# Last batch: odd states' C-weighting moved from the Pool engine to the Vector engine through a PSUM bank, with the turn banks and semaphore counts reworked

A Trainium2 kernel in raw Bass, reviewed for correctness before it was run.

## The reference

~~~python
import numpy as np
import jax
import jax.numpy as jnp
def _softmax(x, axis=-1):
    return jax.nn.softmax(x, axis=axis)
def _gelu(x):
    return jax.nn.gelu(x, approximate=True)
def _silu(x):
    return jax.nn.silu(x)
def _sigmoid(x):
    return jax.nn.sigmoid(x)
def _layernorm(x, axis=-1, eps=1e-05):
    m = jnp.mean(x, axis=axis, keepdims=True)
    v = jnp.var(x, axis=axis, keepdims=True)
    return (x - m) / jnp.sqrt(v + eps)
def _scatter_add(tgt, idx, src, axis=0):
    return tgt.at[idx].add(src)
def _segment_sum(src, seg, n):
    return jax.ops.segment_sum(src, seg, n)
kernel_name = 'mk_decoder_postln_d1_seqx_r8_18f8ac'
def setup_inputs(seed: int=0):
    np.random.seed(seed)
    _w = jnp.asarray
    def _rec_inputs():
        import jax
        import jax.numpy as jnp
        _rk = jax.random.key(seed)
        x = 2.818e-05 + 1 * jax.random.normal(jax.random.fold_in(_rk, 1), (4, 256, 256), jnp.float32)
        _lenS = 256 - jax.random.randint(jax.random.fold_in(_rk, 7), (4,), 0, max(1, 256 // 4) + 1, jnp.int32)
        _lenS2 = 256 - jax.random.randint(jax.random.fold_in(_rk, 8), (4,), 0, max(1, 256 // 4) + 1, jnp.int32)
        _ctx_1024P = jax.random.normal(jax.random.fold_in(_rk, 11), (4, 16, 128), jnp.float32)
        _ctx_1024c = jax.random.dirichlet(jax.random.fold_in(_rk, 511), 0.3 * jnp.ones((16,), jnp.float32), (4, 256))
        _ctx_1024t = jnp.einsum('bsk,bkd->bsd', _ctx_1024c, _ctx_1024P)
        _ctx_1024t = _ctx_1024t * jax.lax.rsqrt(jnp.mean(jnp.square(_ctx_1024t)) + 1e-12) * 0.953939
        ctx_1024 = 7.22013e-05 + 1.00017 * (_ctx_1024t + 0.3 * jax.random.normal(jax.random.fold_in(_rk, 611), (4, 256, 128), jnp.float32))
        return (x, ctx_1024)
    x, ctx_1024 = _rec_inputs()
    def _L0_attn_setup():
        import jax, jax.numpy as jnp
        import numpy as np
        HIDDEN = 256
        HEADS = 32
        HEAD_DIM = HIDDEN // HEADS
        MAX_POS = 64
        TABLE = 2 * MAX_POS - 1
        def _rel_bias(rel_pos, seq_len):
            pos = jnp.arange(seq_len)
            rel = pos[None, :] - pos[:, None] + (MAX_POS - 1)
            rel = jnp.clip(rel, 0, TABLE - 1)
            return rel_pos[rel].mean(axis=-1)
        key = jax.random.key(seed)
        k = jax.random.split(key, 6)
        B, S = (16, 64)
        return {'hidden_states': jax.random.normal(k[0], (B, S, HIDDEN), dtype=jnp.float32), 'wq': jax.random.normal(k[1], (HIDDEN, HIDDEN), dtype=jnp.float32) * 0.02, 'wk': jax.random.normal(k[2], (HIDDEN, HIDDEN), dtype=jnp.float32) * 0.02, 'wv': jax.random.normal(k[3], (HIDDEN, HIDDEN), dtype=jnp.float32) * 0.02, 'wo': jax.random.normal(k[4], (HIDDEN, HIDDEN), dtype=jnp.float32) * 0.02, 'rel_pos': jax.random.normal(k[5], (TABLE, HEAD_DIM), dtype=jnp.float32)}
    _L0_attn_all = _L0_attn_setup()
    _L0_attn_in = {k: v for k, v in _L0_attn_all.items() if k in ('wq', 'wk', 'wv', 'wo', 'rel_pos')}
    del _L0_attn_all
    def _L0_xattn_setup():
        import jax, jax.numpy as jnp
        import numpy as np
        B_, L_, D_MODEL = (4, 256, 128)
        D_STATE, D_CONV, EXPAND = (16, 4, 2)
        D_INNER = EXPAND * D_MODEL
        DT_RANK = (D_MODEL + 15) // 16
        def silu(x):
            return x * jax.nn.sigmoid(x)
        key = jax.random.key(seed)
        ks = jax.random.split(key, 10)
        f32 = jnp.float32
        hidden_states = jax.random.normal(ks[0], (B_, L_, D_MODEL), dtype=f32)
        z = jax.random.normal(ks[1], (B_, D_INNER, L_), dtype=f32)
        in_proj_w = jax.random.normal(ks[2], (D_INNER, D_MODEL), dtype=f32) * 0.02
        conv_w = jax.random.normal(ks[3], (D_INNER, 1, D_CONV), dtype=f32) * 0.1
        conv_b = jax.random.normal(ks[4], (D_INNER,), dtype=f32) * 0.02
        x_proj_w = jax.random.normal(ks[5], (DT_RANK + 2 * D_STATE, D_INNER), dtype=f32) * 0.02
        dt_proj_w = jax.random.uniform(ks[6], (D_INNER, DT_RANK), dtype=f32, minval=-DT_RANK ** (-0.5), maxval=DT_RANK ** (-0.5))
        dt = jnp.exp(jax.random.uniform(ks[7], (D_INNER,), dtype=f32, minval=np.log(0.001), maxval=np.log(0.1)))
        dt_proj_b = jnp.log(jnp.expm1(dt))
        A_log = jnp.log(jnp.broadcast_to(jnp.arange(1, D_STATE + 1, dtype=f32), (D_INNER, D_STATE)))
        D = jnp.ones((D_INNER,), f32)
        return {'hidden_states': hidden_states, 'z': z, 'in_proj_w': in_proj_w, 'conv_w': conv_w, 'conv_b': conv_b, 'x_proj_w': x_proj_w, 'dt_proj_w': dt_proj_w, 'dt_proj_b': dt_proj_b, 'A_log': A_log, 'D': D}
    _L0_xattn_all = _L0_xattn_setup()
    _L0_xattn_in = {k: v for k, v in _L0_xattn_all.items() if k in ('in_proj_w', 'conv_w', 'conv_b', 'x_proj_w', 'dt_proj_w', 'dt_proj_b', 'A_log', 'D')}
    del _L0_xattn_all
    def _L0_ffn_setup():
        import jax, jax.numpy as jnp
        import numpy as np
        D_MODEL = 256
        D_FF = 1024
        N_EXPERTS = 4
        B, S = (2, 256)
        key = jax.random.key(seed)
        ks = jax.random.split(key, 6)
        scale = 0.02
        return {'hidden_states': jax.random.normal(ks[0], (B, S, D_MODEL), dtype=jnp.float32), 'Wr': jax.random.normal(ks[1], (D_MODEL, N_EXPERTS), dtype=jnp.float32) * scale, 'br': jnp.zeros((N_EXPERTS,), dtype=jnp.float32), 'Wg': jax.random.normal(ks[2], (N_EXPERTS, D_MODEL, D_FF), dtype=jnp.float32) * scale, 'Wu': jax.random.normal(ks[3], (N_EXPERTS, D_MODEL, D_FF), dtype=jnp.float32) * scale, 'Wd': jax.random.normal(ks[4], (N_EXPERTS, D_FF, D_MODEL), dtype=jnp.float32) * scale}
    _L0_ffn_all = _L0_ffn_setup()
    _L0_ffn_in = {k: v for k, v in _L0_ffn_all.items() if k in ('Wr', 'br', 'Wg', 'Wu', 'Wd')}
    del _L0_ffn_all
    return {'x': x, 'ctx_1024': ctx_1024, 'L0_attn_wq': _L0_attn_in['wq'], 'L0_attn_wk': _L0_attn_in['wk'], 'L0_attn_wv': _L0_attn_in['wv'], 'L0_attn_wo': _L0_attn_in['wo'], 'L0_attn_rel_pos': _L0_attn_in['rel_pos'], 'L0_xattn_in_proj_w': _L0_xattn_in['in_proj_w'], 'L0_xattn_conv_w': _L0_xattn_in['conv_w'], 'L0_xattn_conv_b': _L0_xattn_in['conv_b'], 'L0_xattn_x_proj_w': _L0_xattn_in['x_proj_w'], 'L0_xattn_dt_proj_w': _L0_xattn_in['dt_proj_w'], 'L0_xattn_dt_proj_b': _L0_xattn_in['dt_proj_b'], 'L0_xattn_A_log': _L0_xattn_in['A_log'], 'L0_xattn_D': _L0_xattn_in['D'], 'L0_ffn_Wr': _L0_ffn_in['Wr'], 'L0_ffn_br': _L0_ffn_in['br'], 'L0_ffn_Wg': _L0_ffn_in['Wg'], 'L0_ffn_Wu': _L0_ffn_in['Wu'], 'L0_ffn_Wd': _L0_ffn_in['Wd']}
def reference(x, ctx_1024, L0_attn_wq, L0_attn_wk, L0_attn_wv, L0_attn_wo, L0_attn_rel_pos, L0_xattn_in_proj_w, L0_xattn_conv_w, L0_xattn_conv_b, L0_xattn_x_proj_w, L0_xattn_dt_proj_w, L0_xattn_dt_proj_b, L0_xattn_A_log, L0_xattn_D, L0_ffn_Wr, L0_ffn_br, L0_ffn_Wg, L0_ffn_Wu, L0_ffn_Wd):
    import jax
    import jax.numpy as jnp
    def _L0_attn_ref(hidden_states, wq, wk, wv, wo, rel_pos):
        import jax, jax.numpy as jnp
        import numpy as np
        HIDDEN = 256
        HEADS = 32
        HEAD_DIM = HIDDEN // HEADS
        MAX_POS = 64
        TABLE = 2 * MAX_POS - 1
        def _rel_bias(rel_pos, seq_len):
            pos = jnp.arange(seq_len)
            rel = pos[None, :] - pos[:, None] + (MAX_POS - 1)
            rel = jnp.clip(rel, 0, TABLE - 1)
            return rel_pos[rel].mean(axis=-1)
        B, S, _ = hidden_states.shape
        scale = jnp.sqrt(jnp.float32(HEAD_DIM))
        q = (hidden_states @ wq.T).reshape(B, S, HEADS, HEAD_DIM).transpose(0, 2, 1, 3)
        k = (hidden_states @ wk.T).reshape(B, S, HEADS, HEAD_DIM).transpose(0, 2, 1, 3)
        v = (hidden_states @ wv.T).reshape(B, S, HEADS, HEAD_DIM).transpose(0, 2, 1, 3)
        scores = jnp.einsum('bhqd,bhkd->bhqk', q, k) / scale
        scores = scores + _rel_bias(rel_pos, S)[None, None]
        attn = jax.nn.softmax(scores, axis=-1)
        ctx = jnp.einsum('bhqk,bhkd->bhqd', attn, v)
        ctx = ctx.transpose(0, 2, 1, 3).reshape(B, S, HIDDEN)
        return ctx @ wo.T
    def _L0_xattn_ref(hidden_states, z, in_proj_w, conv_w, conv_b, x_proj_w, dt_proj_w, dt_proj_b, A_log, D):
        import jax, jax.numpy as jnp
        import numpy as np
        B_, L_, D_MODEL = (4, 256, 128)
        D_STATE, D_CONV, EXPAND = (16, 4, 2)
        D_INNER = EXPAND * D_MODEL
        DT_RANK = (D_MODEL + 15) // 16
        def silu(x):
            return x * jax.nn.sigmoid(x)
        Bsz, L, _ = hidden_states.shape
        d_inner, _, d_conv = conv_w.shape
        dt_rank = dt_proj_w.shape[1]
        d_state = A_log.shape[1]
        x = jnp.einsum('bld,ed->bel', hidden_states, in_proj_w)
        xc = jax.lax.conv_general_dilated(x, conv_w, window_strides=(1,), padding=[(d_conv - 1, 0)], feature_group_count=d_inner, dimension_numbers=('NCH', 'OIH', 'NCH'))
        x = silu(xc + conv_b[None, :, None])
        x_dbl = jnp.einsum('bdl,ed->bel', x, x_proj_w)
        dt_low, Bm, Cm = jnp.split(x_dbl, [dt_rank, dt_rank + d_state], axis=1)
        dt = jnp.einsum('brl,dr->bdl', dt_low, dt_proj_w)
        dt = jax.nn.softplus(dt + dt_proj_b[None, :, None])
        A = -jnp.exp(A_log)
        dt_t = jnp.moveaxis(dt, -1, 0)
        B_t = jnp.moveaxis(Bm, -1, 0)
        C_t = jnp.moveaxis(Cm, -1, 0)
        u_t = jnp.moveaxis(x, -1, 0)
        def step(state, inp):
            d, b, c, u = inp
            dA = jnp.exp(d[..., None] * A)
            state = state * dA + (d * u)[..., None] * b[:, None, :]
            y = jnp.einsum('bdn,bn->bd', state, c)
            return (state, y)
        state0 = jnp.zeros((Bsz, d_inner, d_state), x.dtype)
        _, ys = jax.lax.scan(step, state0, (dt_t, B_t, C_t, u_t))
        y = jnp.moveaxis(ys, 0, 2)
        y = y + D[None, :, None] * x
        y = y * silu(z)
        return jnp.swapaxes(y, 1, 2)
    def _L0_ffn_ref(hidden_states, Wr, br, Wg, Wu, Wd):
        import jax, jax.numpy as jnp
        import numpy as np
        D_MODEL = 256
        D_FF = 1024
        N_EXPERTS = 4
        B, S = (2, 256)
        b, s, d = hidden_states.shape
        x = hidden_states.reshape(-1, d)
        logits = x @ Wr + br
        probs = jax.nn.softmax(logits, axis=-1)
        top_w, top_idx = jax.lax.top_k(probs, 1)
        g = jnp.einsum('td,edf->tef', x, Wg)
        u = jnp.einsum('td,edf->tef', x, Wu)
        h = jax.nn.silu(g) * u
        y = jnp.einsum('tef,efd->ted', h, Wd)
        sel = jnp.take_along_axis(y, top_idx[:, :, None], axis=1)[:, 0]
        out = sel * top_w
        return out.reshape(b, s, d)
    x = _layernorm(x + _L0_attn_ref(x, L0_attn_wq, L0_attn_wk, L0_attn_wv, L0_attn_wo, L0_attn_rel_pos), axis=-1)
    x = _layernorm(x + _L0_xattn_ref(ctx_1024, x, L0_xattn_in_proj_w, L0_xattn_conv_w, L0_xattn_conv_b, L0_xattn_x_proj_w, L0_xattn_dt_proj_w, L0_xattn_dt_proj_b, L0_xattn_A_log, L0_xattn_D), axis=-1)
    x = _layernorm(x + _L0_ffn_ref(x, L0_ffn_Wr, L0_ffn_br, L0_ffn_Wg, L0_ffn_Wu, L0_ffn_Wd), axis=-1)
    return x
_drawn_inputs = setup_inputs
def setup_inputs(seed=0):
    import zlib
    import numpy as np
    out = dict(_drawn_inputs(seed))
    spreads = {'L0_xattn_D': (1.0, 0.6), 'L0_ffn_br': (0.0, 0.8)}
    factors = {'ctx_1024': 4.282,
     'L0_attn_wq': 8.0,
     'L0_attn_wk': 8.0,
     'L0_attn_wv': 8.0,
     'L0_attn_wo': 8.0,
     'L0_attn_rel_pos': 8.0,
     'L0_xattn_in_proj_w': 4.298,
     'L0_xattn_conv_w': 4.486,
     'L0_xattn_conv_b': 8.0,
     'L0_xattn_x_proj_w': 8.0,
     'L0_xattn_dt_proj_w': 8.0,
     'L0_xattn_dt_proj_b': 8.0,
     'L0_xattn_A_log': 8.0,
     'L0_ffn_Wr': 5.705,
     'L0_ffn_Wg': 4.805,
     'L0_ffn_Wu': 4.727,
     'L0_ffn_Wd': 4.749}
    for name, (base, spread) in spreads.items():
        noise = np.random.default_rng([zlib.crc32(name.encode()), seed]).standard_normal(out[name].shape)
        drawn = base * np.exp(spread * noise) if base else spread * noise
        out[name] = jnp.asarray(drawn.astype(out[name].dtype))
    for name, factor in factors.items():
        out[name] = (out[name] * factor).astype(out[name].dtype)
    return out
~~~

## The kernel before

This version passed the check below.

Parts that the change does not touch are left out, as marked.

~~~python
from contextlib import ExitStack
import concourse.bass as bass
from concourse import mybir
F32 = mybir.dt.float32
BF16 = mybir.dt.bfloat16
F16 = mybir.dt.float16
I32 = mybir.dt.int32
U32 = mybir.dt.uint32
ALU = mybir.AluOpType
ACT = mybir.ActivationFunctionType
AX = mybir.AxisListType
P = 128
XR = 40
BATCH, SEQ, DM = 4, 256, 256
TOK = BATCH * SEQ
TT = TOK // P
KT = DM // P
HEADS, DH = 32, 8
HALF = 512
DC = 128
STATES, TAPS, RANK = 16, 4, 8
PAD = TAPS - 1
PB = PAD + SEQ
TABLE = 127
ROWS = 6 * DH
QUADS = HEADS // 4
VW = DH + 1
SPREAD = 2 * SEQ - 1
QB = P // 2
EXPERTS, DFF = 4, 1024
FT = DFF // P
SLOTS = TT + EXPERTS - 1
EPS = 1e-5
KEEP_WARM = 60
BC_RING = 4
LOG1P = [0.99999994, -0.499994934, 0.333190948, -0.24842976, 0.191059828, -0.136631951, 0.0782253519,
         -0.0295048691, 0.00523260189]
RSQRT_SEED = 0x5F3759DF
FAR = 2048
def decoder_layer(nc, x, ctx_in, wq, wk, wv, wo, rel_pos, in_proj_w, conv_w, conv_b, x_proj_w, dt_proj_w,
                  dt_proj_b, A_log, D, Wr, br, Wg, Wu, Wd, out):
    with ExitStack() as stack:
        def sb(name, shape, dt=F32):
            return stack.enter_context(nc.sbuf_tensor(name, shape, dt))
        def sem(name):
            return stack.enter_context(nc.semaphore(name))
        def dram(name, shape, dt):
            return nc.dram_tensor(name, shape, dt, kind="Internal").ap()
        diag_d = dram("diag_d", (1, SPREAD), F32)
        qp_d = dram("qp_d", (HEADS, 3, DH, TOK), BF16)
        kp_d = dram("kp_d", (HEADS, 6, DH, TOK), BF16)
        bc_d = dram("bc_d", (BATCH, STATES, 2, SEQ), F32)
        x2_d = dram("x2_d", (TOK, DM), F32)
        xres = sb("xres", [P, TT, DM])
# ... lines 55 to 70 left out
        ARENA = 41 * 1024
        arena = sb("arena", [P, ARENA])
        top = [0]
        def carve(cols, *shape, dt=F32, rows=P):
# ... lines 75 to 81 left out
            if len(shape) == 3:
                a = a.rearrange("p (a b c) -> p a b c", a=shape[0], b=shape[1])
            return a
        stacks = [carve(HEADS // 2 * SEQ // 2, HEADS // 2, SEQ, dt=BF16) for _ in range(4)]
        qst, kst = stacks[0::2], stacks[1::2]
# ... lines 87 to 93 left out
        rcp = carve(16)
        acol = carve(KT * STATES, KT, STATES)
        lg = carve(TT * EXPERTS, TT, EXPERTS)
        weights_at = stacks_top + 4096 + 4096 + 1024
# ... lines 98 to 108 left out
        tiles_at = top[0]
        hst = [carve(HALF, KT, SEQ) for _ in range(4)]
        dBu = [carve(HALF, KT, SEQ) for _ in range(3)]
        ring_at = top[0]
        bcr = [carve(2 * 2 * SEQ, 2, 2, SEQ) for _ in range(BC_RING)]
        gate_at = weights_end - 3 * KT * SEQ
        assert top[0] <= gate_at and gate_at >= weights_end - FT * DM
# ... lines 116 to 131 left out
        diag = carve(SPREAD + 1, rows=1)
        xpw = carve(DM, rows=RANK + 2 * STATES)
        xpT = carve(KT * XR, KT, XR)
        dtw = carve(KT * RANK, KT, RANK)
# ... lines 136 to 138 left out
        dtb = carve(KT)
        alog = carve(KT * STATES, KT, STATES)
        dcol = carve(KT)
        assert top[0] <= weights_at - 256
# ... lines 143 to 199 left out
        ps = stack.enter_context(nc.psum_tensor("ps", [P, 8, HALF], F32))
        dA = [ps[:, 4 + i, :].rearrange("p (k l) -> p k l", k=KT) for i in range(2)]
        ld_ctx = sem("ld_ctx")
        ld_x = sem("ld_x")
        ld_w = sem("ld_w")
        ld_misc = sem("ld_misc")
        consts = sem("consts")
        pe_fill = sem("pe_fill")
        act_evac = sem("act_evac")
        dve_evac = sem("dve_evac")
        conv_done = sem("conv_done")
        conv_tanh = sem("conv_tanh")
        u_ready = sem("u_ready")
        dbu_ready = sem("dbu_ready")
        dtu_ready = sem("dtu_ready")
        bc_out = sem("bc_out")
        bc_in = [sem(f"bc_in{i}") for i in range(BC_RING)]
        y_out = sem("y_out")
        turned = sem("turned")
        taken = sem("taken")
        row_order = sem("row_order")
        sp_exp = sem("sp_exp")
        hc_ready = sem("hc_ready")
        a_exp = sem("a_exp")
        dt_ready = sem("dt_ready")
        scan_in = sem("scan_in")
        da_ready = sem("da_ready")
        scanned = sem("scanned")
        y_added = sem("y_added")
        dve_mark = sem("dve_mark")
        dve_order = sem("dve_order")
        act_order = sem("act_order")
        pool_order = sem("pool_order")
        part_ready = [[sem(f"part_ready{n}{i}") for i in range(3)] for n in range(2)]
        part_out = sem("part_out")
        diag_ready = sem("diag_ready")
        diag_out = sem("diag_out")
        hank_in = sem("hank_in")
        hank_ready = sem("hank_ready")
        ones_rows = sem("ones_rows")
        stack_in = [[sem(f"stack_in{b}{h}") for h in range(2)] for b in range(2)]
        m_ready = [sem(f"m_ready{h}") for h in range(2)]
# ... lines 242 to 278 left out
        F_CTX, F_INW, F_DTW, F_XIN, F_XT, F_WT, F_Q, F_V, F_LOW, F_DT, F_K = \
            0, 2, 3, 4, 8, 12, 16, 20, 24, 26, 30
        FILLS = 34
        DVE_FILLS = [F_INW] + list(range(F_Q, F_V)) + list(range(F_K, FILLS))
        N_CTX = 9 * 16
        def wait_evac(eng, j):
            if j in DVE_FILLS:
                eng.wait_ge(dve_evac, DVE_FILLS.index(j) + 1)
            else:
                eng.wait_ge(act_evac, j + 1 - sum(i < j for i in DVE_FILLS))
        A_UNITS = {slot: [] for slot in [(0, -2), (0, -1)] + [(b, qd) for b in range(BATCH) for qd in range(QUADS)]}
        for b in range(BATCH):
            for i in range(32):
                if b == 0:
                    slot = (0, (-2, -2, -1, 0, 1)[i // 8 if i < 16 else 2 + (i - 16) // 6])
                else:
                    slot = (b - 1, i // 4 if i < 16 else 4 + (i - 16) // 6)
                A_UNITS[slot].append((b, i // 2 ^ 8 * (b % 2), i % 2))
        for slot in A_UNITS:
            for n, (b, pair, qt) in enumerate(A_UNITS[slot]):
                A_UNITS[slot][n] = (b, pair, qt)
        def half_of(b, turn):
            return turn ^ b % 2
        def quad_of(b, qd):
            return qd ^ 4 * (b % 2)
        def quarter(units, i):
            return units[len(units) * i // 4:len(units) * (i + 1) // 4]
        class Turns:
            def __init__(self):
                self.count, self.last, self.banks = 0, {}, (0, 1)
            def next(self):
                bank = self.banks[self.count % len(self.banks)]
                before = self.last.get(bank, -1)
                self.last[bank] = self.count
                self.count += 1
                return bank, before + 1
        SCALE = float(DH) ** -0.5
        @block.sync
        def _(sp):
            sp.dma_start(ctx_tok, ctx_in.rearrange("b (t p) d -> p (b t) d", p=P)).then_inc(ld_ctx, 16)
            sp.dma_start(inw, in_proj_w.rearrange("(k p) d -> p k d", p=P)).then_inc(ld_ctx, 16)
            sp.dma_start(xpw, x_proj_w).then_inc(ld_ctx, 16)
            sp.dma_start(dtw, dt_proj_w.rearrange("(k p) r -> p k r", p=P)).then_inc(ld_ctx, 16)
            sp.dma_start(cw, conv_w.rearrange("(k p) o t -> p k (o t)", p=P)).then_inc(ld_ctx, 16)
# ... lines 323 to 333 left out
            sp.dma_start(br_s[:, :],
                         br.rearrange("(o e) -> o e", o=1).broadcast_to([P, EXPERTS])).then_inc(ld_misc, 16)
            sp.wait_ge(diag_ready, 1)
            sp.dma_start(diag_d, diag[:, 0:SPREAD]).then_inc(diag_out, 16)
# ... lines 338 to 348 left out
            with nc.allow_non_contiguous_dma(reason="rows of 1 KB"):
                for i in range(2):
                    lo = RANK + STATES * i
                    sp.dma_start(bc_d[:, :, i, :].rearrange("b n l -> n b l"),
                                 xdbl[lo:lo + STATES, :].rearrange("n (b l) -> n b l", b=BATCH)).then_inc(bc_out, 16)
            def store_part(dst, part, at):
                for m in range(KT):
# ... lines 356 to 358 left out
            for i in range(3):
                sp.wait_ge(part_ready[0][i], 4 if i == 0 else 1)
                store_part(qp_d, parts[0][i], (i, 3))
            for i, slots in enumerate(((0, 1, 2), (3, 4), (5,))):
                sp.wait_ge(part_ready[1][i], 4 if i == 0 else 1)
                for c in slots:
                    store_part(kp_d, parts[1][i], (c, 6))
            sp.wait_ge(part_out, 16 * 18)
            def load_stack(b, hh):
                lo, h0 = 64 * hh, hh * HEADS // 2
                done = stack_in[b % 2][hh]
                sp.dma_start(kst[b % 2][lo:lo + ROWS, :, :],
                             bass.AP(tensor=kp_d.tensor, offset=h0 * ROWS * TOK + b * SEQ,
                                     ap=[[TOK, ROWS], [ROWS * TOK, HEADS // 2], [1, SEQ]])).then_inc(done, 16)
                for rows in (24, 16, 8):
                    sp.dma_start(qst[b % 2][lo:lo + rows, :, :],
                                 bass.AP(tensor=qp_d.tensor, offset=h0 * 24 * TOK + b * SEQ,
                                         ap=[[TOK, rows], [24 * TOK, HEADS // 2], [1, SEQ]])).then_inc(done, 16)
                    lo += rows
            def send_max(b, hh):
                sp.wait_ge(m_ready[hh], b + 1)
                sp.dma_start(qst[b % 2][64 * hh + ROWS:64 * hh + ROWS + 1, :, :], negmT[hh]).then_inc(m_in[hh], 16)
            def load_bc(c):
                if c >= BC_RING:
                    sp.wait_ge(hc_ready, 2 * (c - BC_RING) + 2)
                    sp.wait_ge(dbu_ready, 2 * (c - BC_RING) + 2)
                sp.dma_start(bcr[c % BC_RING],
                             bass.AP(tensor=bc_d.tensor, offset=4 * SEQ * c, ap=[[0, P], [1, 4 * SEQ]])
                             ).then_inc(bc_in[c % BC_RING], 16)
            for b in range(2):
                sp.wait_ge(ones_rows, b + 1)
                if b:
                    sp.wait_ge(hank_ready, 1)
                for h in range(2):
                    load_stack(b, half_of(b, h))
                if b == 0:
                    sp.wait_ge(bc_out, 32)
                    sp.wait_ge(pe_fill, FILLS)
                    sp.wait_ge(part_ready[1][2], 1)
                    for c in range(BC_RING):
                        load_bc(c)
            send_max(0, 0)
            sp.wait_ge(scan_in, 1)
# ... lines 402 to 414 left out
            for slot in range(QUADS * BATCH):
                b, qd = slot // QUADS, slot % QUADS
                if slot + BC_RING < QUADS * BATCH:
                    load_bc(slot + BC_RING)
                if slot == 1:
                    send_max(0, 1)
# ... lines 421 to 432 left out
                if qd % 2 == 0 and early:
                    load_gate_up(*early.pop(0))
            sp.wait_ge(y_added, STATES * BATCH)
            for e in range(1, EXPERTS):
                load_gate_up(wu_s, Wu, e)
# ... lines 438 to 445 left out
        def _(pool):
# ... lines 447 to 491 left out
            def over_k(row):
                return row.rearrange("p (o l) -> p o l", o=1).broadcast_to([P, KT, SEQ])
            def inject(m):
                b, c = m // STATES, m // 2
                pool.wait_ge(bc_in[c % BC_RING], 16 * (c // BC_RING + 1))
                if m >= 3:
                    pool.wait_ge(scanned, m - 2)
                g.tensor_tensor(dBu[m % 3], dtu[:, :, b * SEQ:(b + 1) * SEQ], over_k(bcr[c % BC_RING][:, m % 2, 0, :]),
                                ALU.mult).then_inc(dbu_ready, 1)
            def weigh_state(m):
                h = hst[m % 4]
                pool.wait_ge(scanned, m + 1)
                g.tensor_tensor(h, h, over_k(bcr[m // 2 % BC_RING][:, m % 2, 1, :]), ALU.mult).then_inc(hc_ready, 1)
            inject(0)
            inject(1)
# ... lines 507 to 523 left out
                pool.wait_ge(sg_ready, b + 1)
                pool.wait_ge(y_out, b + 1)
                link(g.tensor_tensor(sg, sg, xres[:, 2 * b:2 * b + 2, :], ALU.mult))
                g.tensor_tensor(gated, sg, yT[:, :, b * SEQ:(b + 1) * SEQ], ALU.mult).then_inc(gated_ready, 1)
            for m in range(STATES * BATCH):
                b = m // STATES
                if b and m % STATES == 10:
                    scale_of(b - 1, mean1_ready, rstd1_ready)
                if b and m % STATES == 13:
                    gate(b - 1)
                if b >= 2 and m % STATES == 0:
                    scale_of(b - 2, mean2_ready, rstd2_ready)
                if m == STATES * BATCH - 1:
                    scale_of(BATCH - 2, mean2_ready, rstd2_ready)
                if m == 3 * STATES + 8:
                    routing_constants()
                if m + 2 < STATES * BATCH:
                    inject(m + 2)
                weigh_state(m)
            def gather(s):
                g.indirect_dma_start(out=rows_s[:, s, :], out_offset=None, in_=x2_d,
                                     in_offset=bass.IndirectOffsetOnAxis(ap=idx[:, s:s + 1], axis=0),
                                     bounds_check=TOK - 1, oob_is_err=False).then_inc(rows_in[s], 16)
            def hand_row(s):
                pool.wait_ge(rows_in[s], 16)
                if s:
                    pool.wait_ge(xt_pe, s)
                g.tensor_copy(xrow, rows_s[:, s, :]).then_inc(xrow_ready, 1)
            def scatter(s):
                pool.wait_ge(row_ready, s + 2)
                g.indirect_dma_start(out=out.rearrange("b s d -> (b s) d"),
                                     out_offset=bass.IndirectOffsetOnAxis(ap=idx[:, s:s + 1], axis=0),
                                     in_=rows_s[:, s, :], in_offset=None,
                                     bounds_check=TOK - 1, oob_is_err=False).then_inc(out_done, 16)
            pool.wait_ge(x2_out, 16 * BATCH)
            pool.wait_ge(idx_ready, 1)
            for s in range(3):
# ... lines 561 to 574 left out
        def _(pe):
            mm = nc.tensor.matmul
            def begin(j):
                if j >= 8:
                    wait_evac(pe, j - 8)
                return j % 8
            pe.wait_ge(consts, 1)
            pe.wait_ge(ld_ctx, N_CTX)
# ... lines 583 to 586 left out
            R = XR
# ... lines 588 to 645 left out
            project_u(F_LOW, xpT, XR)
            wait_evac(pe, F_LOW + 1)
            for k in range(KT):
                for hf in range(2):
                    bank = begin(F_DT + 2 * k + hf)
                    mm(ps[:, bank, :], dtwT[:, k * P:(k + 1) * P], xdbl[0:RANK, hf * HALF:(hf + 1) * HALF],
                       start=True, stop=True).then_inc(pe_fill, 1)
            project_x(1, F_K)
            wait_evac(pe, F_K + 3)
            wait_evac(pe, F_DT + 3)
            pe.wait_ge(hank_ready, 1)
            def keep_warm(count, bank=7):
                for _ in range(count):
                    mm(ps[:, bank, :], flip[:, :], hank_hi[:, :, :].rearrange("p q k -> p (q k)"), start=True,
                       stop=True)
            keep_warm(KEEP_WARM)
            def sum_states(m):
                b, n = m // STATES, m % STATES
                pe.wait_ge(hc_ready, m + 1)
                if n == 0 and b:
                    pe.wait_ge(y_out, b)
                mm(ps[:, 7, :], identf[:, :], hst[m % 4].rearrange("p k l -> p (k l)"), start=(n == 0),
                   stop=(n == STATES - 1)).then_inc(y_added, 1)
            turns, max_at = Turns(), {}
            def turn():
                bank, free = turns.next()
                if free:
                    pe.wait_ge(taken, free)
                return bank
            def all_taken():
                pe.wait_ge(taken, turns.count)
            def begin_a(b, pair, qt):
                bank = turn()
                max_at[b, pair // 8] = turns.count
                return bank
            def keys_a(bank, b, pair, qt, i):
                lo, h = 64 * (pair // 8), 2 * pair % 16 + i
                mm(ps[:, bank, i * SEQ:(i + 1) * SEQ], qst[b % 2][lo:lo + ROWS, h, qt * P:(qt + 1) * P],
                   kst[b % 2][lo:lo + ROWS, h, :], start=(i == 0), stop=False, skip_group_check=True)
            def bias_a(bank, b, pair, qt):
                mm(ps[:, bank, :].rearrange("p (h k) -> p h k", h=2), flip[:, :],
                   hank_hi[:, qt:qt + 1, :].broadcast_to([P, 2, SEQ]), start=False, stop=True,
                   skip_group_check=True).then_inc(turned, 1)
            def scores_a(*unit):
# ... lines 690 to 693 left out
            def scores_b(b, qd, kt, pr, unit=None):
                n = 4 * (QUADS * b + qd) + 2 * kt + pr
                at = begin_a(*unit) if unit else None
                if n >= 2:
                    pe.wait_ge(p_ready, n - 1)
# ... lines 699 to 711 left out
                for c in range(SEQ // QB):
                    last = mm(view[:, :, c * QB:(c + 1) * QB],
                              hank2[:, SEQ // QB - 1 - c, kt * P:(kt + 1) * P],
                              flip2[:, :].rearrange("p (o k) -> p o k", o=1).broadcast_to([P, 2, QB]),
                              start=False, stop=True, skip_group_check=True)
                last.then_inc(b_scores, 1)
# ... lines 718 to 734 left out
            def ctx_rows(b, qt):
                return (prob[0] if qt and b == BATCH - 1 else ctxn)[:, 0:DM]
            def ctx_cols(b, qt):
                return prob[0][:, DM:2 * DM] if qt and b == BATCH - 1 else ctxnT
            def tail(b, step):
                qt, k = step // 4, step % 4
                if k < 2:
                    pe.wait_ge(pv_out, QUADS * (b + 1) + 1)
                else:
                    all_taken()
                bank = turn()
# ... lines 746 to 749 left out
                elif k == 2:
                    for i in range(KT):
                        last = nc.tensor.transpose(ps[:, bank, i * P:(i + 1) * P], ctx_rows(b, qt)[:, i * P:(i + 1) * P],
                                                   identf[:, :])
                else:
                    for i in range(KT):
                        last = mm(ps[:, bank, 0:DM], ctx_cols(b, qt)[:, i * P:(i + 1) * P], woT[:, i, :], start=(i == 0),
# ... lines 757 to 779 left out
                        last = mm(ps[:, bank, lt * EXPERTS:(lt + 1) * EXPERTS], x2T[:, k, lt * P:(lt + 1) * P],
                                  wr_s[:, k, :], start=(k == 0), stop=(k == KT - 1))
                last.then_inc(turned, 1)
            pe.wait_ge(stack_in[0][0], 16 * 4)
            for unit in A_UNITS[0, -2]:
                scores_a(*unit)
                keep_warm(1)
            turn_max(0, 0)
            pe.wait_ge(stack_in[0][1], 16 * 4)
            for unit in A_UNITS[0, -1]:
                scores_a(*unit)
            keep_warm(9)
            for b in range(BATCH):
                for qd in range(QUADS):
                    if qd % 4 == 0:
                        pe.wait_ge(m_in[half_of(b, qd // 4)], 16 * (b + 1))
                    if qd in (0, 4) and b + 1 < BATCH:
                        pe.wait_ge(stack_in[(b + 1) % 2][half_of(b + 1, qd // 4)], 16 * 4 * ((b + 1) // 2 + 1))
                    for i in range(4):
                        m = 2 * (QUADS * b + qd) + i // 2
                        if i % 2 == 1 and m >= 2:
                            sum_states(m - 2)
                        units = quarter(A_UNITS[b, qd], i)
                        scores_b(b, qd, i // 2, i % 2, units[0] if units else None)
                        for unit in units[1:]:
                            scores_a(*unit)
                        if b >= 2 and (qd, i) == (1, 2):
                            turn_x2(b - 2)
                        if b >= 2 and (qd, i) == (2, 0):
                            route(b - 2)
                        if b and 1 <= qd <= 4 and i % 2 == 1:
                            tail(b - 1, 2 * (qd - 1) + i // 2)
                        if b and (qd, i) == (7, 0):
                            turn_back(b - 1)
                        if (b, qd, i) == (0, 2, 3):
                            turn_max(0, 1)
                        if b + 1 < BATCH and (qd, i) in ((5, 1), (7, 1)):
                            turn_max(b + 1, half_of(b + 1, qd // 7))
                        if i == 1 and (b or qd):
                            weigh(b - (qd == 0), (qd - 1) % QUADS)
            weigh(BATCH - 1, QUADS - 1)
            for m in (STATES * BATCH - 2, STATES * BATCH - 1):
                sum_states(m)
            turns.banks = (0, 1, 2)
            for step in (0, 1, 4, 5):
                tail(BATCH - 1, step)
            turn_x2(BATCH - 2)
            for step in (2, 6, 3, 7):
                tail(BATCH - 1, step)
            route(BATCH - 2)
            keep_warm(16, 3)
            turn_back(BATCH - 1)
            keep_warm(16, 3)
            turn_x2(BATCH - 1)
            route(BATCH - 1)
            keep_warm(8, 3)
            pe.wait_ge(oh_ready, 1)
            pe.wait_ge(consts, 4)
            oh_cols = ohb.rearrange("p e t -> p (e t)")
            mm(ps[:, 5, 0:EXPERTS * TT], ltri, oh_cols, start=True, stop=True)
            mm(ps[:, 6, 0:EXPERTS * TT], ones_b, oh_cols, start=True, stop=True).then_inc(count_pe, 1)
            keep_warm(20, 4)
            for t in range(TT):
# ... lines 843 to 876 left out
            def expert_of(s):
                return pe.value_load(e_int[0:1, bass.ds(s, 1)], min_val=0, max_val=EXPERTS - 1)
            keep_warm(16, 4)
            pe.wait_ge(idx_ready, 1)
# ... lines 881 to 896 left out
        def _(act):
            A = nc.scalar.activation
            def filled(j):
                act.wait_ge(pe_fill, j + 1)
                return j % 8
            act.wait_ge(ld_ctx, N_CTX)
            A(acol, alog, ACT.Exp).then_inc(a_exp, 1)
# ... lines 904 to 918 left out
            for w in range(4):
                bank = filled(F_WT + w)
                dst = wT[:, w * KT:(w + 1) * KT, :] if w < 3 else woT[:, :, :]
                A(dst.rearrange("p k o -> p (k o)"), ps[:, bank, :], ACT.Copy).then_inc(act_evac, 1)
            def first_parts(n, f, sc):
# ... lines 924 to 933 left out
            for j in range(4):
                if j < KT:
                    act.wait_ge(conv_done, j + 1)
                    A(tb[:, j, :], ta[:, j, :], ACT.Tanh).then_inc(conv_tanh, 1)
                else:
                    act.wait_ge(u_ready, j - KT + 1)
                    A(yT[:, j - KT, :], u[:, j - KT, :], ACT.Copy, scale=dcol[:, j - KT:j - KT + 1])
# ... lines 941 to 958 left out
            def decay(m, k):
                b, n = m // STATES, m % STATES
                if m >= 2:
                    act.wait_ge(scanned, m - 1)
                A(dA[m % 2][:, k, 1:SEQ], dts[:, k, b * SEQ + 1:(b + 1) * SEQ], ACT.Exp,
                  scale=acol[:, k, n:n + 1]).then_inc(da_ready, 1)
            act.wait_ge(scan_in, 1)
# ... lines 966 to 984 left out
            for n in range(4 * QUADS * BATCH):
# ... lines 986 to 989 left out
                A(prob[2 * (slot % 2) + kt][:, pr * HALF:(pr + 1) * HALF], ps[:, 2 + n % 2, :],
                  ACT.Exp).then_inc(p_ready, 1)
                if n // 2 + 1 < STATES * BATCH:
                    decay(n // 2 + 1, n % 2)
                if n % 4 == 2 and slot:
# ... lines 995 to 1033 left out
        def _(dve):
# ... lines 1035 to 1048 left out
            lo = SEQ - 64
            v.tensor_copy(diag[:, 0:lo], diag[:, lo:lo + 1].broadcast_to([1, lo]))
            link(v.tensor_copy(diag[:, lo + TABLE:SPREAD],
                               diag[:, lo + TABLE - 1:lo + TABLE].broadcast_to([1, SPREAD - lo - TABLE])))
            v.tensor_copy(diag[:, SPREAD:SPREAD + 1], diag[:, 0:1]).then_inc(diag_ready, 1)
            v.tensor_scalar_mul(cw, cw, 0.5)
            link(v.tensor_scalar_mul(cb, cb, 0.5))
            for k in range(KT):
# ... lines 1057 to 1059 left out
                for j in range(PAD):
                    ins = v.scalar_tensor_tensor(out=o, in0=xin[:, k, :, j:j + SEQ], scalar=cw[:, k, j:j + 1],
                                                 in1=o, op0=ALU.mult, op1=ALU.add)
                    if j < PAD - 1:
                        link(ins)
                    else:
                        ins.then_inc(conv_done, 1)
            for k in range(KT):
# ... lines 1068 to 1086 left out
            dve.sem_inc(hank_ready, 1)
            turns = Turns()
            def turn():
                bank, _ = turns.next()
                dve.wait_ge(turned, turns.count)
                return bank
            def maxima(b, pair, qt):
                bank = turn()
# ... lines 1095 to 1114 left out
                        for _ in range(2):
                            maxima(*units.pop(0))
                    dve.wait_ge(dve_order, order[0])
                link(v.tensor_tensor(dts[:, k, :], dts[:, k, :], tb[:, k, :], ALU.add))
            dve.wait_ge(pe_fill, FILLS)
            dve.sem_inc(dt_ready, 1)
            link(v.tensor_tensor(dtu[:, :, 0:SEQ], dts[:, :, 0:SEQ], u[:, :, 0:SEQ], ALU.mult))
            for i in range(2):
                link(v.memset(dA[i][:, :, 0:1], 0.0))
            link(v.memset(ps[:, 6, :], 0.0))
            dve.sem_inc(pv_out, 1)
            dve.sem_inc(scan_in, 1)
            def scan(m):
                flat = "p k l -> p (k l)"
                dve.wait_ge(dbu_ready, m + 1)
                dve.wait_ge(da_ready, 2 * m + 2)
                if m >= 4:
                    dve.wait_ge(y_added, m - 3)
                v.tensor_tensor_scan(out=hst[m % 4].rearrange(flat), data0=dA[m % 2].rearrange(flat),
                                     data1=dBu[m % 3].rearrange(flat), initial=0.0, op0=ALU.mult,
                                     op1=ALU.add).then_inc(scanned, 1)
            def put_y(b):
                dve.wait_ge(y_added, STATES * (b + 1))
                y = yT[:, :, b * SEQ:(b + 1) * SEQ]
                v.tensor_tensor(y, y, ps[:, 7, :].rearrange("p (k l) -> p k l", k=KT), ALU.add).then_inc(y_out, 1)
            def ctx_rows(b, qt):
                return (prob[0] if qt and b == BATCH - 1 else ctxn)[:, 0:DM]
            def ctx_cols(b, qt):
                return prob[0][:, DM:2 * DM] if qt and b == BATCH - 1 else ctxnT
            def put_max(b, hh):
                bank = turn()
                if b:
                    dve.wait_ge(m_in[hh], 16 * b)
                link(v.tensor_scalar_mul(negmT[hh], ps[0:HEADS // 2, bank, 0:SEQ], -1.0))
                dve.sem_inc(m_ready[hh], 1)
                dve.sem_inc(taken, 1)
            def tail(b, step):
                qt, k = step // 4, step % 4
                bank = turn()
                if k < 2:
                    dve.wait_ge(taken, turns.count - 1)
                    quad = ps[:, bank, :].rearrange("p (h c) -> p h c", c=32)
                    link(v.reciprocal(rcp.rearrange("p (h o) -> p h o", o=1), quad[:, :, DH:VW]))
                    v.tensor_tensor(ctx_rows(b, qt)[:, k * P:(k + 1) * P].rearrange("p (h d) -> p h d", d=DH),
                                    quad[:, :, 0:DH],
                                    rcp.rearrange("p (h o) -> p h o", o=1).broadcast_to([P, 16, DH]),
                                    ALU.mult).then_inc(taken, 1)
                elif k == 2:
                    v.tensor_copy(ctx_cols(b, qt), ps[:, bank, 0:DM]).then_inc(taken, 1)
                else:
                    t = 2 * b + qt
                    v.tensor_tensor(xres[:, t, :], xres[:, t, :], ps[:, bank, 0:DM], ALU.add).then_inc(taken, 1)
                    dve.wait_ge(taken, turns.count)
                    link(v.bn_stats(stats[:, t, :], xres[:, t, :]))
                    link(v.bn_aggr(mv[:, t, :], stats[:, t, :]))
# ... lines 1170 to 1209 left out
                    link(v.bn_aggr(mv[:, t, :], stats[:, t, :]))
                dve.sem_inc(mean2_ready, 1)
            def put_x2(b):
                bank = turn()
                v.tensor_copy(x2T.rearrange("p k t -> p (k t)"), ps[:, bank, :]).then_inc(taken, 1)
            def put_logits(b):
                bank = turn()
                v.tensor_tensor(lg[:, 2 * b:2 * b + 2, :],
                                ps[:, bank, 0:2 * EXPERTS].rearrange("p (t e) -> p t e", e=EXPERTS),
                                br_s[:, :].rearrange("p (o e) -> p o e", o=1).broadcast_to([P, 2, EXPERTS]),
                                ALU.add).then_inc(taken, 1)
            for unit in units:
                maxima(*unit)
            put_max(0, 0)
            for unit in A_UNITS[0, -1]:
                maxima(*unit)
            for b in range(BATCH):
                for qd in range(QUADS):
                    for i in range(4):
                        m = 2 * (QUADS * b + qd) + i // 2
                        for unit in quarter(A_UNITS[b, qd], i):
                            maxima(*unit)
                        if i % 2 == 0:
                            scan(m)
                        if b and (qd, i) == (1, 0):
                            put_y(b - 1)
                        if b >= 2 and (qd, i) == (1, 2):
                            put_x2(b - 2)
                        if b >= 2 and (qd, i) == (2, 0):
                            put_logits(b - 2)
                        if b and 1 <= qd <= 4 and i % 2 == 1:
                            tail(b - 1, 2 * (qd - 1) + i // 2)
                        if b and (qd, i) == (7, 0):
                            add_mixed(b - 1)
                        if (b, qd, i) == (0, 2, 3):
                            put_max(0, 1)
                        if b + 1 < BATCH and (qd, i) in ((5, 1), (7, 1)):
                            put_max(b + 1, half_of(b + 1, qd // 7))
            turns.banks = (0, 1, 2)
            put_y(BATCH - 1)
            for step in (0, 1, 4, 5):
# ... lines 1251 to 1260 left out
            put_logits(BATCH - 1)
            dve.wait_ge(taken, turns.count)
            link(v.tensor_reduce(lmax, lg, axis=AX.X, op=ALU.max))
            lmax3 = lmax.rearrange("p (t o) -> p t o", o=1).broadcast_to([P, TT, EXPERTS])
            link(v.tensor_tensor(oh, lg, lmax3, ALU.is_ge))
            link(v.tensor_tensor(lg, lg, lmax3, ALU.subtract))
# ... lines 1267 to 1281 left out
            for e in range(EXPERTS):
                link(v.tensor_tensor_scan(out=incl[:, e, :], data0=ones32[:, 0:TT], data1=total[:, e, :],
                                          initial=0.0, op0=ALU.mult, op1=ALU.add))
            link(v.tensor_tensor(over, incl[:, :, TT - 1:TT].broadcast_to([P, EXPERTS, TT]),
                                 thr.rearrange("p (o t) -> p o t", o=1).broadcast_to([P, EXPERTS, TT]), ALU.is_gt))
            link(v.tensor_reduce(ntile, over, axis=AX.X, op=ALU.add))
            link(v.tensor_tensor_scan(out=tile_incl, data0=ones32[:, 0:EXPERTS], data1=ntile, initial=0.0,
                                      op0=ALU.mult, op1=ALU.add))
            link(v.tensor_tensor(tile0, tile_incl, ntile, ALU.subtract))
            link(v.tensor_tensor(within, within, incl, ALU.add))
            link(v.tensor_tensor(within, within, total, ALU.subtract))
            link(v.scalar_tensor_tensor(out=within, in0=tile0.rearrange("p (e o) -> p e o", o=1)
                                        .broadcast_to([P, EXPERTS, TT]), scalar=float(P), in1=within,
                                        op0=ALU.mult, op1=ALU.add))
            link(v.tensor_tensor(within, within, ohb, ALU.mult))
# ... lines 1297 to 1341 left out
            ROW_STEPS = 13
# ... lines 1343 to 1347 left out
_INS = ["x", "ctx_1024", "L0_attn_wq", "L0_attn_wk", "L0_attn_wv", "L0_attn_wo", "L0_attn_rel_pos",
# ... lines 1349 to 1351 left out
def kernel(**inputs):
# ... lines 1353 to 1357 left out
    for name in _INS:
        a = _np.ascontiguousarray(inputs[name])
        arrays[f"in_{name}"] = a
        args.append(nc.dram_tensor(f"in_{name}", a.shape, mybir.dt.from_np(a.dtype), kind="ExternalInput").ap())
    args.append(nc.dram_tensor("out_0", (BATCH, SEQ, DM), F32, kind="ExternalOutput").ap())
    decoder_layer(nc, *args)
    r = _run(nc, [arrays], core_ids=[0])
    return r.results[0]["out_0"]
~~~

## The change

In the last batch no score maxima remain, so the Vector engine has slack while Pool is loaded with injecting and weighing every state. The change hands the C multiply of odd states in that batch to Vector. The scan writes its state to PSUM bank 1, and Vector multiplies it by the C row into the usual `hst` slot. Turns shrink to bank 0 for that batch, and a new semaphore `hc_vector` splits the old `hc_ready` count between the two producers.

~~~diff
--- before.py
+++ after.py
@@ -219,8 +219,9 @@
         taken = sem("taken")
         row_order = sem("row_order")
         sp_exp = sem("sp_exp")
         hc_ready = sem("hc_ready")
+        hc_vector = sem("hc_vector")
         a_exp = sem("a_exp")
         dt_ready = sem("dt_ready")
         scan_in = sem("scan_in")
         da_ready = sem("da_ready")
@@ -300,8 +301,14 @@
         def half_of(b, turn):
             return turn ^ b % 2
         def quad_of(b, qd):
             return qd ^ 4 * (b % 2)
+        H_BANK = 1
+        def on_vector(m):
+            return m >= STATES * (BATCH - 1) and m % 2 == 1
+        def weighed(m):
+            mine = sum(on_vector(i) for i in range(m + 1))
+            return m + 1 - mine, mine
         def quarter(units, i):
             return units[len(units) * i // 4:len(units) * (i + 1) // 4]
         class Turns:
             def __init__(self):
@@ -379,9 +386,12 @@
                 sp.wait_ge(m_ready[hh], b + 1)
                 sp.dma_start(qst[b % 2][64 * hh + ROWS:64 * hh + ROWS + 1, :, :], negmT[hh]).then_inc(m_in[hh], 16)
             def load_bc(c):
                 if c >= BC_RING:
-                    sp.wait_ge(hc_ready, 2 * (c - BC_RING) + 2)
+                    pool_part, vector_part = weighed(2 * (c - BC_RING) + 1)
+                    sp.wait_ge(hc_ready, pool_part)
+                    if vector_part:
+                        sp.wait_ge(hc_vector, vector_part)
                     sp.wait_ge(dbu_ready, 2 * (c - BC_RING) + 2)
                 sp.dma_start(bcr[c % BC_RING],
                              bass.AP(tensor=bc_d.tensor, offset=4 * SEQ * c, ap=[[0, P], [1, 4 * SEQ]])
                              ).then_inc(bc_in[c % BC_RING], 16)
@@ -538,9 +548,10 @@
                 if m == 3 * STATES + 8:
                     routing_constants()
                 if m + 2 < STATES * BATCH:
                     inject(m + 2)
-                weigh_state(m)
+                if not on_vector(m):
+                    weigh_state(m)
             def gather(s):
                 g.indirect_dma_start(out=rows_s[:, s, :], out_offset=None, in_=x2_d,
                                      in_offset=bass.IndirectOffsetOnAxis(ap=idx[:, s:s + 1], axis=0),
                                      bounds_check=TOK - 1, oob_is_err=False).then_inc(rows_in[s], 16)
@@ -660,9 +671,12 @@
                        stop=True)
             keep_warm(KEEP_WARM)
             def sum_states(m):
                 b, n = m // STATES, m % STATES
-                pe.wait_ge(hc_ready, m + 1)
+                if on_vector(m):
+                    pe.wait_ge(hc_vector, weighed(m)[1])
+                else:
+                    pe.wait_ge(hc_ready, weighed(m)[0])
                 if n == 0 and b:
                     pe.wait_ge(y_out, b)
                 mm(ps[:, 7, :], identf[:, :], hst[m % 4].rearrange("p k l -> p (k l)"), start=(n == 0),
                    stop=(n == STATES - 1)).then_inc(y_added, 1)
@@ -794,8 +808,10 @@
                     if qd % 4 == 0:
                         pe.wait_ge(m_in[half_of(b, qd // 4)], 16 * (b + 1))
                     if qd in (0, 4) and b + 1 < BATCH:
                         pe.wait_ge(stack_in[(b + 1) % 2][half_of(b + 1, qd // 4)], 16 * 4 * ((b + 1) // 2 + 1))
+                    if (b, qd) == (BATCH - 1, 0):
+                        turns.banks = (0,)
                     for i in range(4):
                         m = 2 * (QUADS * b + qd) + i // 2
                         if i % 2 == 1 and m >= 2:
                             sum_states(m - 2)
@@ -820,8 +836,9 @@
             weigh(BATCH - 1, QUADS - 1)
             for m in (STATES * BATCH - 2, STATES * BATCH - 1):
                 sum_states(m)
             turns.banks = (0, 1, 2)
+            pe.wait_ge(hc_vector, weighed(STATES * BATCH - 1)[1])
             for step in (0, 1, 4, 5):
                 tail(BATCH - 1, step)
             turn_x2(BATCH - 2)
             for step in (2, 6, 3, 7):
@@ -1129,11 +1146,16 @@
                 dve.wait_ge(dbu_ready, m + 1)
                 dve.wait_ge(da_ready, 2 * m + 2)
                 if m >= 4:
                     dve.wait_ge(y_added, m - 3)
-                v.tensor_tensor_scan(out=hst[m % 4].rearrange(flat), data0=dA[m % 2].rearrange(flat),
+                h = ps[:, H_BANK, :].rearrange("p (k l) -> p k l", k=KT) if on_vector(m) else hst[m % 4]
+                v.tensor_tensor_scan(out=h.rearrange(flat), data0=dA[m % 2].rearrange(flat),
                                      data1=dBu[m % 3].rearrange(flat), initial=0.0, op0=ALU.mult,
                                      op1=ALU.add).then_inc(scanned, 1)
+                if on_vector(m):
+                    dve.wait_ge(scanned, m + 1)
+                    c = bcr[m // 2 % BC_RING][:, m % 2, 1, :].rearrange("p (o l) -> p o l", o=1).broadcast_to([P, KT, SEQ])
+                    v.tensor_tensor(hst[m % 4], h, c, ALU.mult).then_inc(hc_vector, 1)
             def put_y(b):
                 dve.wait_ge(y_added, STATES * (b + 1))
                 y = yT[:, :, b * SEQ:(b + 1) * SEQ]
                 v.tensor_tensor(y, y, ps[:, 7, :].rearrange("p (k l) -> p k l", k=KT), ALU.add).then_inc(y_out, 1)
@@ -1224,8 +1246,10 @@
             for unit in A_UNITS[0, -1]:
                 maxima(*unit)
             for b in range(BATCH):
                 for qd in range(QUADS):
+                    if (b, qd) == (BATCH - 1, 0):
+                        turns.banks = (0,)
                     for i in range(4):
                         m = 2 * (QUADS * b + qd) + i // 2
                         for unit in quarter(A_UNITS[b, qd], i):
                             maxima(*unit)
~~~

## The check

The check is the build for the chip, then a run in the instruction-level simulator with its race detector on. The run must end, and the outputs must be finite and agree with the reference within bounds. The ways it can end:

A. it passes
B. a data race: two accesses to the same memory (SBUF, PSUM or DRAM) that nothing orders, a PSUM bank conflict among them
C. a semaphore race: a wait that different increments can meet, or an increment or clear that is not ordered with a wait and can change what the wait sees
D. deadlock or hang: instructions wait on each other for ever, whether the build finds the cycle, the simulator stops, or the run times out
E. NaN or inf turns up in an output or on the way
F. wrong values: finite, but they differ from the reference by more than the check allows
G. a read of memory that was never written or still holds another tile's data, or an access out of bounds
H. the build refuses the kernel: no space, an operand or instruction that the hardware rules do not allow, or a check of the builder such as low-precision accumulation
I. the chip stops the program with an error

## The review, before the run

**Counts.** `on_vector(m)` holds for m = 49, 51, …, 63, which is eight states. Pool therefore increments `hc_ready` 56 times and Vector increments `hc_vector` 8 times. `weighed(49)` is (49, 1), `weighed(50)` is (50, 1) and `weighed(63)` is (56, 8). `sum_states` waits on the semaphore of the engine that produced state m, at the right count. Each semaphore has one incrementing engine, in program order.

**`bcr` ring.** The last reuse is `load_bc(31)`, which needs chunk 27 free, that is m = 54 and 55. `weighed(55)` gives (52, 4), and SP waits for both parts as well as `dbu_ready`. Vector has no direct wait on `bc_in`. It waits `dbu_ready >= m + 1`, and Pool's `inject(m)` waited for that chunk's `bc_in`, so the read of the C row is ordered.

**`hst` ring.** The multiply writes `hst[m % 4]` after `dve.wait_ge(y_added, m - 3)`, so `sum_states(m - 4)` has finished. PE reads it after `hc_vector`. This is safe.

**Scan to multiply.** The read of bank 1 follows `dve.wait_ge(scanned, m + 1)`. The read-after-write on one engine is closed.

**Pool running ahead.** `inject(m)` still waits `scanned >= m - 2`, so `dBu[m % 3]` is protected without the skipped `weigh_state`. `weigh_state(60)` still precedes `gate(2)` at m = 61, so ordering through `scanned` survives there.

**Bank 1 on entry.** A-units for batch 3 occupy slots (2,0) to (2,6), and none fall in (2,7). The last turns before the switch are `add_mixed(1)` and `put_max(3, …)` at (2,7). The `link` in `put_max` closes all earlier Vector reads. PE writes to bank 1 were already observed through `turned`. PE and DVE set `turns.banks = (0,)` at the same point in the same turn sequence, so their bank choices agree.

**Bank 1 on exit.** The `turns.last` entry for bank 1 is old, so the turn's own wait is trivial. `pe.wait_ge(hc_vector, 8)` covers the multiply of state 63, and `sum_states(63)` already waits for it.

**Deadlock with one turn bank.** Each PE turn of batch 3 after the first now needs the previous turn taken.
- `turn_x2(1)` at (3,1,2) needs Vector's `tail(2,0)`. That sits behind `scan(50)`, which needs scores only up to (3,0,3).
- `tail(2,1)` at (3,1,3) needs `put_x2(1)` behind `scan(51)`, which needs the score at (3,1,1).
- `tail(2,2)` already used `all_taken()`.

Every need points backwards in PE order, so no cycle appears.

**Operands.** The scan reads one PSUM input (`dA`) and writes fp32 PSUM. The multiply reads one PSUM input and one SBUF broadcast. This respects the limit in the Trainium skill's PSUM page of one PSUM tensor input per Vector instruction. The shapes are `[P, KT, SEQ]` throughout, and the arithmetic is the same fp32 multiply.

**Least trusted place.** The next odd scan reuses bank 1 on the Vector engine after the multiply's read. For most pairs a `link` in `tail` or `add_mixed` falls between. In quads 5 and 6 there are no tails. Between the multiply of state 59 and `scan(61)` there is only `scan(60)`.

The waits of `scan(61)` prove less than the multiply of state 59:
- `y_added >= 58` proves only `sum_states(57)`.
- `da_ready >= 124` proves `scanned >= 60`, which is scan 59 itself.
- `dbu_ready >= 62` proves `scanned >= 59`.

So this write-after-read rests on Vector's in-order stream alone. The hardware queue is strict FIFO, and the earlier read stream ends before the later write begins. The write-after-write against scan 59 is closed by the wait on `scanned`.

A detector that demands a semaphore even for a same-engine write-after-read would report it. The existing `dve.wait_ge(taken, turns.count - 1)` before `rcp` is rewritten suggests some caution about that pattern. An in-order read followed by a write is more likely accepted.

Chances: A 61, B 28, C 2, D 3, E 1, F 2, G 1, H 2, I 0.

Forecast: A.

## The result

The version failed with a data race.

~~~text
RaceCondition: Single-core race (core 0)
WRITE(ps) without proper synchronization with prior op READ(ps) which is DVE instruction #324, but this WRITE is only synchronized with DVE instructions through #323.
Prior Instruction I-5678 : DVE TensorTensor wait:S[scanned]>=60 out=[dt.float32@arena_set+33280:[[41984, 128], [1, 512]]] in=[dt.float32@ps_set+512:[[4096, 128], [1, 512]], dt.float32@arena_set+37120:[[41984, 128], [0, 2], [1, 256]]] op=AluOpType.mult  update:S[hc_vector]++1
Current Instruction I-5686 : DVE TensorScalarPtr wait:S[y_added]>=58 out=[dt.float32@ps_set+512:[[4096, 128], [1, 512]]] in=[dt.float32@ps_set+2560:[[4096, 128], [1, 512]], 0, dt.float32@arena_set+34304:[[41984, 128], [1, 512]]] op0=AluOpType.mult reverse0=False op1=AluOpType.add reverse1=False apply_transpose=False is_tensor_scalar_addr=False is_scalar_tensor_tensor=True is_tensor_tensor_scan=True negate_second_output=False  update:S[scanned]++1
~~~

## The repair

A later version passed the same check. Against the failing version:

~~~diff
--- before.py
+++ after.py
@@ -1141,18 +1141,20 @@
             link(v.memset(ps[:, 6, :], 0.0))
             dve.sem_inc(pv_out, 1)
             dve.sem_inc(scan_in, 1)
             def scan(m):
                 flat = "p k l -> p (k l)"
                 dve.wait_ge(dbu_ready, m + 1)
                 dve.wait_ge(da_ready, 2 * m + 2)
                 if m >= 4:
                     dve.wait_ge(y_added, m - 3)
+                if on_vector(m) and weighed(m)[1] > 1:
+                    dve.wait_ge(hc_vector, weighed(m)[1] - 1)
                 h = ps[:, H_BANK, :].rearrange("p (k l) -> p k l", k=KT) if on_vector(m) else hst[m % 4]
                 v.tensor_tensor_scan(out=h.rearrange(flat), data0=dA[m % 2].rearrange(flat),
                                      data1=dBu[m % 3].rearrange(flat), initial=0.0, op0=ALU.mult,
                                      op1=ALU.add).then_inc(scanned, 1)
                 if on_vector(m):
                     dve.wait_ge(scanned, m + 1)
                     c = bcr[m // 2 % BC_RING][:, m % 2, 1, :].rearrange("p (o l) -> p o l", o=1).broadcast_to([P, KT, SEQ])
                     v.tensor_tensor(hst[m % 4], h, c, ALU.mult).then_inc(hc_vector, 1)
             def put_y(b):
~~~

## Why

**The two instructions.** The message can be tied to states by its wait values. The prior instruction waits `S[scanned]>=60`. In `scan`, the multiply runs after `dve.wait_ge(scanned, m + 1)`, so m = 59. The current instruction waits `S[y_added]>=58`. The scan runs after `dve.wait_ge(y_added, m - 3)`, so m = 61. Both touch `ps_set+512`, which is bank 1, the `H_BANK` of the change. The multiply of state 59 reads the bank, and the scan of state 61 overwrites it. This is a write after a read on one engine, and no semaphore orders the two.

**What the scan of state 61 had waited for.**
- `dve.wait_ge(y_added, m - 3)` gives 58, so `sum_states(57)` is done. That implies the multiply of state 57, not that of 59.
- `dve.wait_ge(da_ready, 2 * m + 2)` gives 124. `decay(61, k)` itself waited `act.wait_ge(scanned, m - 1)`, which is 60, so the scan of state 59 is done.
- `dve.wait_ge(dbu_ready, m + 1)` gives 62. `inject(61)` waited `pool.wait_ge(scanned, m - 2)`, which is 59, so the scan of state 58 is done.

The furthest point any of these proves is the scan of state 59. That is the Vector instruction directly before the multiply. It fits the message: the read is #324, and the write is "only synchronized with DVE instructions through #323". That #323 is this scan is inferred from the code, since no numbering is shown.

**Why this pair.** An odd state m is scanned at i = 2 of quad (m - 48) // 2 of the last batch.
- **Up to state 59.** Quads 1 to 4 run `tail(b - 1, …)` at odd i. Between each pair of odd states from 49 to 59 lies at least one tail with a visible `link`: the reciprocal for k < 2, or `bn_stats` for k = 3. `link` is used throughout the kernel to order Vector with itself, although its body is not printed.
- **61 to 63.** `add_mixed(b - 1)` at (7, 0) falls between, and the function body printed just before `put_x2`, which appears to be its end, also contains a `link`.
- **59 to 61.** The code visits i = 3 of quad 5 and i = 0, 1 of quad 6. No tail runs there. `put_max` needs `b + 1 < BATCH`, and the last batch has no maxima. Only `scan(60)` falls between, and `scan(61)` does not wait for it.

The accidental ordering thus has one hole, and the tool reported exactly that pair.

**Why the old version had no such pair.** The scan wrote `hst[m % 4]`, whose readers were covered by the `y_added` wait four states later. The new bank is a ring of depth one. `y_added` trails four states, so it cannot guard a buffer that is reused after two.

**The repair.** It adds only
`if on_vector(m) and weighed(m)[1] > 1:` and
`dve.wait_ge(hc_vector, weighed(m)[1] - 1)`.
For m = 61, `weighed(61)[1]` is 7, so the scan waits for `hc_vector` 6. The multiplies of states 49, 51, 53, 55, 57 and 59 make six, so the wait names the completion of the racing read. The test `> 1` leaves out state 49, which has no predecessor in the bank from this path. The awaited multiply comes earlier in the same Vector stream and needs nothing later, so the wait cannot deadlock.

This is an ordering on the reader's own completion, so it cures the race and does not merely hide it. Both added lines serve it. For the other pairs they make explicit what `link` already gave by accident. The repaired version passed the check.

## On a chip

Harm on a chip looks unlikely, though nothing shown measures this case. The Trainium skill's PSUM page calls the VectorE queue strict FIFO, and `scan(60)` stands in that queue between the read and the overwrite. Its VectorE page measures same-engine staleness only for a read after a write, and reports that one intervening Vector instruction removes it.

## The review in hindsight

The review found the fault and then forecast against it. It named the exact pair, the multiply of state 59 and `scan(61)`, and worked out `y_added >= 58`, `da_ready >= 124` and `dbu_ready >= 62`. The message later confirmed the pair and the first of these waits. It still chose A at 61 and gave B 28.

The step that went wrong is "An in-order read followed by a write is more likely accepted." It rests on "The hardware queue is strict FIFO", which is a fact about the chip's queue. It was carried over unchecked to a detector that, as the run shows, did not accept queue order for this pair.

The code already argued the other way. `dve.wait_ge(taken, turns.count - 1)` stands before `link(v.reciprocal(rcp…` apparently because an earlier tail's multiply, which increments `taken`, read `rcp`. Both are Vector instructions, so this is a semaphore paid for a same-engine write after a read. The review quoted that line and reduced it to "some caution about that pattern". A kernel that passed this detector while paying for such a wait was evidence about the rule that deserved more weight.

## What to carry to other kernels

When a change gives an engine a buffer that it both writes and reads, check the write-after-read on that same engine at the buffer's new depth: find a wait that names the completion of the last read. A wait inherited from a deeper ring can prove too little; here `y_added` trailed four states while the bank was reused after two. Walk every reuse, since ordering lent by unrelated work can cover all pairs but one. For this race detector, in-order issue of two compute instructions on the Vector engine is not synchronization.
